# A change to a kernel

A Trainium2 kernel in raw Bass. Each change is traced through the code before it is run; then its result is given, and at the end why.

## The inputs

The reference program's inputs, by name, type and shape:

~~~text
L0_attn_x: float32 [16, 512, 128]
L0_attn_Wq: float32 [128, 128]
L0_attn_Wk: float32 [128, 128]
L0_attn_Wv: float32 [128, 128]
L0_attn_Wo: float32 [128, 128]
L0_attn_W_down_kv: float32 [128, 32]
L0_attn_W_up_k: float32 [32, 128]
L0_attn_W_up_v: float32 [32, 128]
L0_ffn_wq: float32 [128, 128]
L0_ffn_wk: float32 [128, 128]
L0_ffn_wv: float32 [128, 128]
L0_ffn_wo: float32 [128, 128]
L0_ffn_w_router: float32 [128, 8]
L0_ffn_wg: float32 [8, 128, 384]
L0_ffn_wu: float32 [8, 128, 384]
L0_ffn_wd: float32 [8, 384, 128]
L0_ffn_g1: float32 [128]
L0_ffn_g2: float32 [128]
~~~

## The kernel

This version passes the check below. Parts that the changes do not touch are left out, as marked.

~~~python
from contextlib import ExitStack
import numpy as np
import concourse.bass as bass
from concourse import mybir
F32 = mybir.dt.float32
BF16 = mybir.dt.bfloat16
I32 = mybir.dt.int32
ALU = mybir.AluOpType
ACT = mybir.ActivationFunctionType
AX = mybir.AxisListType
P = 128
BATCH, SEQ, D = 16, 512, 128
HEADS, HD = 16, 8
QT = SEQ // P
# ... lines 15 to 21 left out
NEG = -3.0e38
DECAYED, CAUSAL = 1, 2
HEADS_PER_GROUP = 4
GROUPS = HEADS // HEADS_PER_GROUP
UNITS = HEADS_PER_GROUP * QT
# ... lines 27 to 31 left out
Q_UP, K_DOWN, Q_DOWN, K_UP = range(4)
STACKS = {DECAYED: [Q_UP, Q_DOWN, K_DOWN, K_UP], CAUSAL: [Q_UP, K_DOWN]}
SPLIT_AT = {DECAYED: [(1, 6), (1, 9), (2, 2), (2, 6)], CAUSAL: [(1, 12), (2, 7)]}
NEAR_LOADS = 3
FAR_LOADS = 2
MAX_LOADS = {DECAYED: 6, CAUSAL: 3}
PREP_CHAIN = {DECAYED: 2, CAUSAL: 6}
def wait(eng, sem, value):
    if isinstance(value, int) and value <= 0:
        return
    eng.wait_ge(sem, value)
def wait_apart(eng, passed, sem, value):
    wait(eng, sem, value)
    if not isinstance(value, int):
        eng.sem_inc(passed, 1)
def finishing(b, g, par, ka, kp):
    if g < 2:
        return (b - 1, g + 2, 1 - par, kp) if kp else None
    return (b, g - 2, par, ka) if ka else None
def flushed(b, g, par, ka, kp):
    if g < 3:
        return (b - 1, g + 1, 1 - par, kp) if kp else None
    return (b, 0, par, ka) if ka else None
def scored(b, g, par, ka, kp):
    if g == 0:
        return (b - 1, GROUPS - 1, 1 - par, kp) if kp else None
    return (b, g - 1, par, ka) if ka else None
def attention_program(nc, t, decayed, sems, bounded=None):
    batches = decayed + BATCH
    again = "" if decayed else "_again"
    def tensors_before(p, kind):
        return 4 * p if kind == DECAYED else 4 * decayed + 2 * (p - decayed)
    def max_loads(b, g, kind):
        s, n = GROUPS * b + g, GROUPS * decayed
        if kind == DECAYED:
            return 16 * MAX_LOADS[DECAYED] * (s + 1)
        return 16 * (MAX_LOADS[DECAYED] * n + MAX_LOADS[CAUSAL] * (s - n + 1))
    def prep_chain(p, kind):
        return PREP_CHAIN[DECAYED] * (p if kind == DECAYED else decayed) + \
            (0 if kind == DECAYED else PREP_CHAIN[CAUSAL] * (p - decayed))
    def run_stream(eng, body):
        body(-1, 1, None, None, DECAYED if decayed else CAUSAL)
        for kind, first in ((DECAYED, 0), (CAUSAL, decayed)):
            if kind == DECAYED and not decayed:
                continue
            body(first, 0, kind, DECAYED if first else None, kind)
            if first == 0:
                body(1, 1, kind, kind, kind)
                body(2, 0, kind, kind, kind)
                first = 2
            pairs = (BATCH - 2 - first % BATCH) // 2
            with eng.Fori(0, pairs) as i:
                body(2 * i + first + 1, 1, kind, kind, kind)
                body(2 * i + first + 2, 0, kind, kind, kind)
            first += 2 * pairs + 1
            body(first, 1, kind, kind, CAUSAL if kind == DECAYED else None)
        body(batches, 0, None, CAUSAL, None)
    ctx = ExitStack()
    with ctx:
        def sb(name, shape, dt=F32):
            return ctx.enter_context(nc.sbuf_tensor(name + again, shape, dt))
        def pb(name, shape, dt=F32):
# ... lines 94 to 112 left out
        minus_half = sb("minus_half", [P, QT])
        x_in = sb("x_in", [P, QT, D])
        xn = sb("xn", [P, QT, D])
        xr = sb("xr", [P, QT, D])
        x_t = sb("x_t", [P, SEQ])
        y = sb("y", [P, QT, D])
# ... lines 119 to 126 stand in the diff
        y_moments = sb("y_moments", [P, QT, 2])
        rstd = sb("rstd", [P, QT])
        rms = sb("rms", [P, QT])
        small = sb("small", [P, 4, QT])
        y_rstd = sb("y_rstd", [P, QT])
        y_small = sb("y_small", [P, QT])
# ... lines 133 to 139 stand in the diff
        wk = {DECAYED: sb("wk_a", [P, D]), CAUSAL: sb("wk_f", [P, D])}
        wv = {DECAYED: sb("wv_a", [P, D]), CAUSAL: sb("wv_f", [P, D])}
        wo = {DECAYED: sb("wo_a", [P, D]), CAUSAL: sb("wo_f", [P, D])}
        wq_rot = sb("wq_rot", [P, HEADS, HD])
        wk_rot = sb("wk_rot", [P, HEADS, HD])
        ones = sb("ones", [P, 1])
        squares = sb("squares", [P, 2])
        def stacked(par, k):
            return near[par][:, k, :, :] if k < 2 else far[:, k - 2, :, :]
        score_a = [pb(f"score_a{i}", [P, SEQ]) for i in range(2)]
        score_b = [pb(f"score_b{i}", [P, 2 * SEQ]) for i in range(2)]
# ... lines 151 to 156 stand in the diff
        dve_setup = sem("dve_setup")
        pool_setup = sem("pool_setup")
        fold_made = sem("fold_made")
        fold_taken = sem("fold_taken")
        squares_summed = sem("squares_summed")
        ones_loaded = sem("ones_loaded")
# ... lines 163 to 174 left out
        v_made, v_taken = sem("v_made"), sem("v_taken")
# ... lines 176 to 183 left out
        a_scored, a_maxed = sem("a_scored"), sem("a_maxed")
        max_chain = sem("max_chain")
        maxt_made, maxt_taken = sem("maxt_made"), sem("maxt_taken")
        max_rows_loaded = sem("max_rows_loaded")
        b_scored, b_exped, b_masked = sem("b_scored"), sem("b_exped"), sem("b_masked")
        pv_done, pv_taken = sem("pv_done"), sem("pv_taken")
        ot_made, ot_taken = sem("ot_made"), sem("ot_taken")
        inverse_ready = sem("inverse_ready")
        oo_made, oo_taken = sem("oo_made"), sem("oo_taken")
        y_made, y_taken = sem("y_made"), sem("y_taken")
# ... lines 194 to 201 left out
        CONSTS = [(ident, t["ident"]), (g1, t["g1"].rearrange("(d a) -> d a", a=1)),
                  (wq[DECAYED], t["Wq"]), (wo[DECAYED], t["Wo"]),
                  (wq[CAUSAL], t["wq"]), (wk[CAUSAL], t["wk"]), (wv[CAUSAL], t["wv"]),
                  (wo[CAUSAL], t["wo"]), (grow, t["grow" if decayed else "cosines"]),
                  (shrink, t["shrink" if decayed else "sines"]),
# ... lines 207 to 213 left out
        def _(sp):
            for dst, src in () if not decayed else ((wk_in, t["Wk"]), (wv_in, t["Wv"]), (up_k, t["Up_k"]), (up_v, t["Up_v"]),
# ... lines 216 to 221 left out
            for keys in (stacked(0, K_DOWN), stacked(1, K_DOWN), stacked(0, K_UP)):
                sp.dma_start(keys[MAX_ROW:MAX_ROW + 3, :, :],
                             ones3[:, :].unsqueeze(1).to_broadcast([3, HEADS, SEQ])).then_inc(ones_loaded, 16)
            wait_apart(sp, sp_passed, ones_loaded, 48)
            def load_max_rows(grp):
                b, g, par, kind = grp
                s = GROUPS * b + g
                wait_apart(sp, sp_passed, maxt_taken, s + 1)
                h = HEADS_PER_GROUP * g
# ... lines 231 to 237 stand in the diff
                k = STACKS[kind][i]
                dst = t["scratch"][par, k].rearrange("h d n s -> (h d) n s")
                for first, end, part in Q_RUNS if k in (Q_UP, Q_DOWN) else K_RUNS:
                    n = end - first
                    src = parts[:, i, 0:n, :] if k in (Q_UP, Q_DOWN) else \
                        parts[:, i, part:part + 1, :].to_broadcast([P, n, SEQ])
                    sp.dma_start(dst[:, first:end, :], src).then_inc(parts_stored, 16)
            def load_stack(par, k, h0, h1, signal):
                src = t["scratch"][par, k, h0:h1].rearrange("h d n s -> (d n) h s")
                sp.dma_start(stacked(par, k)[0:TERM_ROWS, h0:h1, :], src).then_inc(signal, 16)
            def load_near(p, kind, par):
                wait_apart(sp, sp_passed, parts_stored, 48 * (tensors_before(p, kind) + len(STACKS[kind])))
                wait_apart(sp, sp_passed, b_scored, 64 * (p - 1))
                load_stack(par, Q_UP, 0, HEADS, near_loaded)
                load_stack(par, K_DOWN, 0, HEADS, near_loaded)
                sp.dma_start(stacked(par, Q_UP)[MAX_ROW:MAX_ROW + 3, :, :],
                             zeros3[:, :].unsqueeze(1).to_broadcast([3, HEADS, SEQ])).then_inc(near_loaded, 16)
            def load_far(b, g, par):
                wait_apart(sp, sp_passed, b_scored, 64 * (b - 1) + UNITS * (g + 1))
                wait_apart(sp, sp_passed, far_loaded, 16 * FAR_LOADS * (GROUPS * b + g))
                h = HEADS_PER_GROUP * g
                load_stack(par, Q_DOWN, h, h + HEADS_PER_GROUP, far_loaded)
                load_stack(par, K_UP, h, h + HEADS_PER_GROUP, far_loaded)
            def body(b, par, ka, kp, kn):
                p, q = b + 1, b - 1
                if kn:
                    wait_apart(sp, sp_passed, xn_ready, p)
                    wait_apart(sp, sp_passed, y_ready, b - 1)
                    if kn == CAUSAL and decayed:
                        wait_apart(sp, sp_passed, y_stored, 16 * (p - decayed + 1))
                    src = t["x"][p] if kn == DECAYED else t["x1"][p - decayed]
                    sp.dma_start(x_in[:, :, :], src.rearrange("(t p) d -> p t d", p=P)).then_inc(x_loaded, 16)
                if kn == CAUSAL and ka == DECAYED:
                    wait_apart(sp, sp_passed, k_taken, decayed)
                    sp.dma_start(grow[:, :], t["cosines"]).then_inc(rope_loaded, 16)
                    sp.dma_start(shrink[:, :], t["sines"]).then_inc(rope_loaded, 16)
                if kp:
                    load_max_rows(scored(b, 0, par, ka, kp))
                if ka == DECAYED:
                    load_far(b, 1, par)
                if kn == CAUSAL:
                    wait_apart(sp, sp_passed, xn_ready, p + 1)
                    sp.dma_start(t["ln_x1"][p - decayed].rearrange("(t p) d -> p t d", p=P), xn[:, :, :])\
                      .then_inc(ln_stored, 16)
                if ka:
                    load_max_rows(scored(b, 1, par, ka, kp))
                if ka == DECAYED:
                    load_far(b, 2, par)
                if kp:
                    if kn:
                        wait_apart(sp, sp_passed, xn_ready, p + 1)
                    wait_apart(sp, sp_passed, y_ready, q)
                    if kp == CAUSAL:
                        wait_apart(sp, sp_passed, ln_stored, 16 * (q - decayed + 1))
# ... lines 292 to 302 stand in the diff
                    load_near(p, kn, 1 - par)
                if ka:
                    load_max_rows(scored(b, 3, par, ka, kp))
                if kn == DECAYED:
                    load_far(p, 0, 1 - par)
                if kp:
                    wait_apart(sp, sp_passed, y_ready, q + 1)
                    dst = t["x1"][q] if kp == DECAYED else t["h"][q - decayed]
                    sp.dma_start(dst.rearrange("(t p) d -> p t d", p=P), y[:, :, :]).then_inc(y_stored, 16)
            run_stream(sp, body)
            wait_apart(sp, sp_passed, y_stored, 16 * batches)
            wait_apart(sp, sp_passed, ln_stored, 16 * BATCH)
        @block.tensor
        def _(pe):
            pe.wait_ge(consts_loaded, 16 * len(CONSTS))
            if decayed:
                pe.wait_ge(dve_setup, 3)
                nc.tensor.transpose(bank[:, 0:P], wkv, ident[:, :]).then_inc(fold_made, 1)
                pe.wait_ge(fold_taken, 1)
                nc.tensor.matmul(bank[0:LATENT, 0:P], down, wkv_t, start=True, stop=True).then_inc(fold_made, 1)
                pe.wait_ge(fold_taken, 2)
                nc.tensor.matmul(bank[:, 0:P], down_t, up_k, start=True, stop=True).then_inc(fold_made, 1)
                pe.wait_ge(fold_taken, 3)
                nc.tensor.matmul(bank[:, 0:P], down_t, up_v, start=True, stop=True).then_inc(fold_made, 1)
                pe.wait_ge(fold_taken, 4)
            pe.wait_ge(dve_setup, 8)
            pe.wait_ge(ones_loaded, 48)
            if decayed:
                pe.wait_ge(dve_setup, 9)
# ... lines 332 to 345 stand in the diff
                kt, j = divmod(u, HEADS_PER_GROUP)
                h, n = HEADS_PER_GROUP * g + j, 64 * b + UNITS * g + u
                wait(pe, b_exped, n - 1)
                if u == 0:
                    pe.wait_ge(max_rows_loaded, max_loads(b, g, kind))
                    if kind == DECAYED:
                        pe.wait_ge(far_loaded, 16 * FAR_LOADS * (GROUPS * b + g + 1))
                ps, cut = score_b[u % 2], P * (kt + 1)
                keys = slice(P * kt, cut)
                if kind == DECAYED:
                    nc.tensor.matmul(ps[:, SEQ - cut:SEQ], stacked(par, K_DOWN)[:, h, keys],
                                     stacked(par, Q_UP)[:, h, 0:cut], start=True, stop=True)
                    nc.tensor.matmul(ps[:, SEQ:2 * SEQ - P * kt], stacked(par, K_UP)[:, h, keys],
                                     stacked(par, Q_DOWN)[:, h, P * kt:SEQ], start=True, stop=True)\
                      .then_inc(b_scored, 1)
                else:
                    nc.tensor.matmul(ps[:, SEQ:2 * SEQ - P * kt], stacked(par, K_DOWN)[:, h, keys],
                                     stacked(par, Q_UP)[:, h, P * kt:SEQ], start=True, stop=True)\
                      .then_inc(b_scored, 1)
            def sum_values(grp, kt, m):
                b, g, par, kind = grp
                if m == 0:
                    pe.wait_ge(b_masked, 64 * b + UNITS * g + HEADS_PER_GROUP * (kt + 1))
                if kt == 0 and m == 0:
                    wait(pe, pv_taken, GROUPS * b + g)
                    pe.wait_ge(v_taken, b + 1)
                cut = P * (kt + 1)
                up = (P * kt, SEQ, cut if kind == DECAYED else 0)
# ... lines 374 to 376 left out
                first, end, at = pieces[m]
                for j in range(HEADS_PER_GROUP):
                    slot = HEADS_PER_GROUP * kt + j
                    last = nc.tensor.matmul(
                        heads_sum[32 * j:32 * j + HD + 1, first:end],
                        values[par][:, kt, HEADS_PER_GROUP * g + j, :],
                        probs[:, slot, at:at + end - first],
                        start=(kt == 0 and m == 0), stop=(kt == QT - 1 and m == len(pieces) - 1))
                if m == len(pieces) - 1:
# ... lines 386 to 392 stand in the diff
                for g in range(GROUPS):
                    now, before = finishing(b, g, par, ka, kp), flushed(b, g, par, ka, kp)
                    maxed = scored(b, g, par, ka, kp)
                    for u in range(UNITS):
                        if u == 6 and maxed:
                            s = GROUPS * maxed[0] + maxed[1]
                            take_bank(maxt_taken, s + 1)
                            pe.wait_ge(max_chain, 5 * (s + 1))
                            for qt in range(QT):
                                last = nc.tensor.transpose(
                                    bank_bf[0:3 * HEADS_PER_GROUP, P * qt:P * (qt + 1)],
                                    max_parts[:, qt, :, :].rearrange("p a j -> p (a j)"), ident_bf[:, :])
                            last.then_inc(maxt_made, 1)
                        if u == 10 and before:
                            s = GROUPS * before[0] + before[1]
                            take_bank(ot_taken, s + 1)
                            pe.wait_ge(pv_taken, s + 1)
                            for qt in range(QT):
# ... lines 411 to 417 stand in the diff
                            else:
                                pe.wait_ge(xr_ready, p - decayed + 1)
                            src = xn if kn == DECAYED else xr
# ... lines 421 to 427 stand in the diff
                              .then_inc(q_made, 1)
                        if (g, u) == (1, 8) and kn == CAUSAL:
                            take_bank(qrot_taken, p - decayed + 1)
                            nc.tensor.matmul(bank[:, :], wq_rot[:, :, :].rearrange("p h d -> p (h d)"), x_t[:, :],
                                             start=True, stop=True).then_inc(qrot_made, 1)
                        if (g, u) == (1, 14) and kn:
                            take_bank(k_taken, p + 1)
                            nc.tensor.matmul(bank[:, :], wk[kn][:, :], x_t[:, :], start=True, stop=True)\
                              .then_inc(k_made, 1)
                        if (g, u) == (2, 2) and kn == CAUSAL:
# ... lines 438 to 449 stand in the diff
                            for qt in range(QT):
                                last = nc.tensor.transpose(bank[:, P * qt:P * (qt + 1)],
                                                           o[:, qt, :, :].rearrange("p h d -> p (h d)"), ident[:, :])
                            last.then_inc(oo_made, 1)
                        if (g, u) == (3, 2) and kp:
                            take_bank(y_taken, q + 1)
                            pe.wait_ge(oo_taken, q + 1)
                            for qt in range(QT):
# ... lines 458 to 465 stand in the diff
                            n = QT + (u - 1) // 2
                            sum_values(before, n // 2, n % 2)
                        if now and u in (10, 11, 13, 15):
                            n = (u - 9) // 2
                            sum_values(now, n // 2, n % 2)
            run_stream(pe, body)
        @block.scalar
        def _(act):
            if decayed:
                for n, (dst, src) in enumerate(((wkv_t, bank[:, 0:P]), (down_t, bank[0:LATENT, 0:P]),
                                                (wk[DECAYED][:, :], bank[:, 0:P]), (wv[DECAYED][:, :], bank[:, 0:P]))):
                    act.wait_ge(fold_made, n + 1)
                    nc.scalar.activation(dst, src, ACT.Copy).then_inc(fold_taken, 1)
            def body(b, par, ka, kp, kn):
                p, q = b + 1, b - 1
                for g in range(GROUPS):
                    now, before = finishing(b, g, par, ka, kp), flushed(b, g, par, ka, kp)
                    maxed = scored(b, g, par, ka, kp)
                    for u in range(UNITS):
                        if (g, u) == (3, 3) and kp == DECAYED:
                            act.wait_ge(y_made, q + 1)
                            wait(act, y_stored, 16 * q)
                            nc.scalar.activation(y[:, :, :].rearrange("p t d -> p (t d)"), bank[:, :], ACT.Copy)\
                              .then_inc(y_taken, 1)
                        if now:
                            nb, ng, _, kind = now
                            kt = u // HEADS_PER_GROUP
                            wide = SEQ + P if kind == DECAYED else SEQ - P * kt
                            first = SEQ - P * (kt + 1) if kind == DECAYED else SEQ
                            act.wait_ge(b_scored, 64 * nb + UNITS * ng + u + 1)
                            wait(act, pv_done, 16 * nb + 4 * ng + kt - 3)
                            nc.scalar.activation(probs[:, u, 0:wide], score_b[u % 2][:, first:first + wide],
                                                 ACT.Exp).then_inc(b_exped, 1)
                        if u == 8 and before:
                            s = GROUPS * before[0] + before[1]
                            act.wait_ge(pv_done, QT * (s + 1))
                            wait(act, ot_made, s)
                            nc.scalar.activation(heads_t[:, :], heads_sum[:, :], ACT.Copy).then_inc(pv_taken, 1)
                        if u == 7 and maxed:
# ... lines 505 to 519 stand in the diff
                                nc.scalar.activation(x_t[:, :], bank[:, :], ACT.Copy, scale=g1[:, 0:1])\
                                  .then_inc(xt_taken, 1)
                        if kn:
                            for i, (sg, su) in enumerate(SPLIT_AT[kn]):
                                n = tensors_before(p, kn) + i
                                if (g, u) == (sg, su):
                                    act.wait_ge(scaled_ready, n + 1)
                                    wait(act, parts_stored, 48 * tensors_before(p, kn))
                                    nc.scalar.activation(parts[:, i, 0, :], scaled[:, i, :], ACT.Copy)\
                                      .then_inc(part0_ready, 1)
                                if (g, u) == (sg, su + 2):
# ... lines 531 to 537 stand in the diff
                            nc.scalar.activation(values[1 - par][:, :, :, 0:HD],
                                                 bank[:, :].rearrange("p (t h d) -> p t h d", t=QT, h=HEADS),
# ... lines 540 to 546 stand in the diff
        def _(dve):
            def link(n, ins):
                ins.then_inc(dve_setup, 1)
                dve.wait_ge(dve_setup, n)
            link(1, nc.vector.memset(ones3[:, :], 1.0))
            nc.vector.memset(near[0][:, :, :, :].rearrange("p a h n -> p (a h n)").bitcast(F32), 0.0)
            link(2, nc.vector.memset(far[:, :, 0:HEADS // 2, :].rearrange("p a h n -> p a (h n)").bitcast(F32), 0.0))
            if decayed:
# ... lines 555 to 562 left out
            link(5, nc.vector.tensor_scalar(wq[CAUSAL][:, :], wq[CAUSAL][:, :], HD ** -0.5, None, ALU.mult))
            half = HD // 2
            for rot, w in ((wq_rot, wq[CAUSAL]), (wk_rot, wk[CAUSAL])):
# ... lines 566 to 572 left out
            if decayed:
                nc.vector.memset(ones[:, :], 1.0)
                dve.wait_ge(fold_taken, 4)
                for i, w in enumerate((wq[DECAYED], wk[DECAYED])):
                    last = nc.vector.tensor_tensor_reduce(out=junk[:, i, 0:D], in0=w[:, :], in1=w[:, :], scale=1.0,
# ... lines 578 to 581 left out
                link(10, nc.vector.tensor_copy(squares[0:1, :], score_a[1][0:1, 0:2]))
# ... lines 583 to 585 left out
            def body(b, par, ka, kp, kn):
                p, q = b + 1, b - 1
                for g in range(GROUPS):
                    before = flushed(b, g, par, ka, kp)
                    for u in range(UNITS):
                        if (g, u) == (1, 9) and kn == CAUSAL:
                            dve.wait_ge(qrot_made, p - decayed + 1)
                            nc.vector.tensor_tensor(scaled[:, 2, :], bank[:, :], shrink[:, :], ALU.mult)\
                              .then_inc(qrot_taken, 1)
                        if (g, u) == (1, 15) and kn == DECAYED:
                            dve.wait_ge(k_made, p + 1)
                            nc.vector.tensor_tensor(scaled[:, 2, :], bank[:, :], shrink[:, :], ALU.mult)\
                              .then_inc(scaled_ready, 1)
                        if (g, u) == (2, 1) and kn == DECAYED:
                            nc.vector.tensor_tensor(scaled[:, 3, :], bank[:, :], grow[:, :], ALU.mult)\
# ... lines 601 to 603 left out
                        if (g, u) == (3, 3) and kp == CAUSAL:
                            dve.wait_ge(y_made, q + 1)
                            wait(dve, y_stored, 16 * q)
                            dve.wait_ge(residual_loaded, 16 * (q + 1))
                            nc.vector.tensor_tensor(y[:, :, :].rearrange("p t d -> p (t d)"), bank[:, :],
                                                    residual[:, :, :].rearrange("p t d -> p (t d)"), ALU.add)\
                              .then_inc(y_taken, 1)
                        if ka:
                            j, qt = divmod(u, QT)
                            s = GROUPS * b + g
                            if u == 0:
                                wait_apart(dve, dve_passed, max_chain, 5 * (s - 3))
                            wait_apart(dve, dve_passed, a_scored, 64 * b + UNITS * g + u + 1)
                            if ka == DECAYED:
                                table, op, keys = decay[:, SEQ - P - P * qt:2 * SEQ - P - P * qt], ALU.mult, SEQ
# ... lines 619 to 626 stand in the diff
                            if i == 0:
                                dve.wait_ge(x_loaded, 16 * (p + 1))
                            last = nc.vector.bn_stats(bn[:, i, :], x_in[:, i, :])
                            if i == QT - 1:
                                last.then_inc(bn_done, 1)
                        if (g, u) == (0, 6) and kn:
                            wait_apart(dve, dve_passed, bn_done, p + 1)
                            wait_apart(dve, dve_passed, chain_done, prep_chain(p, kn))
# ... lines 635 to 642 stand in the diff
                                if kn == CAUSAL:
                                    wait(dve, ln_stored, 16 * (p - decayed))
                                    wait(dve, xr_ready, p - decayed)
                            last = nc.vector.tensor_scalar(xn[:, i, :], x_in[:, i, :], moments[:, i, 0:1],
                                                           rstd[:, i:i + 1], ALU.subtract, ALU.mult)
                            if i == QT - 1:
                                last.then_inc(xn_ready, 1)
                        if u == 11 and before:
                            s = GROUPS * before[0] + before[1]
                            dve.wait_ge(ot_made, s + 1)
                            view = bank[:, :].rearrange("p (t j e) -> p t j e", t=QT, j=HEADS_PER_GROUP)
                            inv = inverse[:, :].rearrange("p (t j) -> p t j", t=QT)
                            nc.vector.reciprocal(inv, view[:, :, :, HD]).then_inc(inverse_ready, 1)
                            dve.wait_ge(inverse_ready, s + 1)
                            if before[1] == 0:
                                wait(dve, oo_made, before[0])
                            h = HEADS_PER_GROUP * before[1]
# ... lines 660 to 666 stand in the diff
                                nc.vector.tensor_tensor(scaled[:, 0, :], bank[:, :], grow[:, :], ALU.mult)\
                                  .then_inc(scaled_ready, 1)
                            else:
                                if ka == DECAYED:
                                    dve.wait_ge(rope_loaded, 32)
                                nc.vector.tensor_tensor(scaled[:, 0, :], bank[:, :], grow[:, :], ALU.mult)\
                                  .then_inc(q_taken, 1)
                        if (g, u) == (1, 5) and kn == DECAYED:
                            nc.vector.tensor_tensor(scaled[:, 1, :], bank[:, :], shrink[:, :], ALU.mult)\
# ... lines 676 to 678 left out
                        if (g, u) == (1, 15) and kn == CAUSAL:
                            dve.wait_ge(k_made, p + 1)
                            nc.vector.tensor_tensor(scaled[:, 1, :], bank[:, :], grow[:, :], ALU.mult)\
                              .then_inc(k_taken, 1)
                        if (g, u) == (2, 3) and kn == CAUSAL:
                            dve.wait_ge(krot_made, p - decayed + 1)
                            nc.vector.tensor_tensor(scaled[:, 3, :], bank[:, :], shrink[:, :], ALU.mult)\
# ... lines 686 to 712 left out
                        if (g, u) == (3, 6) and kp == CAUSAL:
# ... lines 714 to 717 left out
        def _(pool):
# ... lines 719 to 724 left out
            def mask(grp, u):
                b, g, _, kind = grp
                kt, j = divmod(u, HEADS_PER_GROUP)
                wait_apart(pool, pool_passed, b_exped, 64 * b + UNITS * g + u + 1)
                tile = probs[:, u, :]
                if kind == DECAYED:
                    low, high = tile[:, P * kt:P * (kt + 1)], tile[:, P * (kt + 1):P * (kt + 2)]
# ... lines 732 to 739 left out
            def split_maxima(grp):
                b, g, _, _ = grp
                s = GROUPS * b + g
                m, rest, rest2 = maxima[:, g, :, :], minus_max[:, 0, :, :], minus_max[:, 1, :, :]
                part = [max_parts[:, :, i, :] for i in range(3)]
                wait_apart(pool, pool_passed, a_maxed, 64 * b + UNITS * (g + 1))
# ... lines 746 to 755 left out
            def body(b, par, ka, kp, kn):
                p, q = b + 1, b - 1
                for g in range(GROUPS):
                    now = finishing(b, g, par, ka, kp)
                    maxed = scored(b, g, par, ka, kp)
                    if maxed:
                        split_maxima(maxed)
                    for u in range(UNITS):
                        if now:
                            mask(now, u)
                        if (g, u) == (0, 6) and kn:
# ... lines 767 to 774 left out
                            if kn == CAUSAL:
# ... lines 776 to 779 left out
                                nc.gpsimd.tensor_tensor(small[:, 2, :], small[:, 1, :], var, ALU.mult)\
                                  .then_inc(chain_done, 1)
                                wait_apart(pool, pool_passed, chain_done, c + 4)
                                nc.gpsimd.tensor_scalar(small[:, 3, :], small[:, 2, :], RMS_EPS, None, ALU.add)\
                                  .then_inc(chain_done, 1)
# ... lines 785 to 791 stand in the diff
                            nc.gpsimd.tensor_tensor(xr[:, :, :], xn[:, :, :],
                                                    rms[:, :].unsqueeze(2).to_broadcast([P, QT, D]), ALU.mult)\
                              .then_inc(xr_ready, 1)
                        if (g, u) == (1, 9) and kn == CAUSAL:
                            wait_apart(pool, pool_passed, qrot_taken, p - decayed + 1)
                            nc.gpsimd.tensor_tensor(scaled[:, 0, :], scaled[:, 0, :], scaled[:, 2, :], ALU.add)\
                              .then_inc(scaled_ready, 1)
                        if (g, u) == (2, 3) and kn == CAUSAL:
                            wait_apart(pool, pool_passed, krot_taken, p - decayed + 1)
# ... lines 801 to 821 left out
def experts_program(nc, t):
    ctx = ExitStack()
    with ctx:
        def sb(name, shape, dt=F32):
            return ctx.enter_context(nc.sbuf_tensor(name, shape, dt))
        def pb(name, shape, dt=F32):
# ... lines 828 to 903 left out
        def _(sp):
# ... lines 905 to 913 left out
            def body(n, par, more):
                real = not (isinstance(n, int) and n < 0)
# ... lines 916 to 929 left out
        def _(pe):
            pe.wait_ge(weights_loaded, 16 * NW)
            def down(n, par, x):
                m = EXPERTS * n + x
                pe.wait_ge(hidden_made, HC * (m + 1))
                wait(pe, down_taken, m - 1)
                for qt in range(QT):
                    for c in range(HC):
                        last = nc.tensor.matmul(down_ps[x % 2][:, qt, :], hidden[x % 2][:, c, P * qt:P * (qt + 1)],
                                                w_down[:, x, c, :], start=(c == 0), stop=(c == HC - 1))
                last.then_inc(down_made, 1)
            def body(n, par, more):
                real = not (isinstance(n, int) and n < 0)
                for x in range(EXPERTS):
                    if x == 2 and more:
                        pe.wait_ge(hn_ready, n + 2)
                        wait(pe, ht_taken, n + 1)
                        for qt in range(QT):
                            last = nc.tensor.transpose(turn_ps[:, P * qt:P * (qt + 1)], hn[:, qt, :], eye[:, :])
                        last.then_inc(ht_made, 1)
                    if x == 4 and more:
                        pe.wait_ge(ht_taken, n + 2)
                        wait(pe, route_a, 2 * (n + 1))
                        for qt in range(QT):
                            last = nc.tensor.matmul(logits[:, qt, :], h_t[1 - par][:, P * qt:P * (qt + 1)],
# ... lines 955 to 960 left out
                    for c in range(HC):
                        k = HC * (EXPERTS * n + x) + c
                        wait(pe, gate_taken, k - 1)
                        nc.tensor.matmul(gate_ps[(HC * x + c) % 2][:, :], w_gate[:, x, P * c:P * (c + 1)],
                                         h_t[par][:, :], start=True, stop=True).then_inc(gate_made, 1)
                        wait(pe, hidden_made, k - 1)
# ... lines 967 to 974 left out
        def _(act):
            act.wait_ge(weights_loaded, 16 * NW)
            def body(n, par, more):
                real = not (isinstance(n, int) and n < 0)
                for x in range(EXPERTS):
                    if x == 2 and more:
                        act.wait_ge(ht_made, n + 2)
                        wait(act, down_made, EXPERTS * n)
                        nc.scalar.activation(h_t[1 - par][:, :], turn_ps[:, :], ACT.Copy, scale=g2[:, 0:1])\
                          .then_inc(ht_taken, 1)
                    if x == 5 and more:
                        act.wait_ge(route_a, 2 * (n + 2))
                        wait(act, route_b, ROUTE * (n + 1))
# ... lines 988 to 990 left out
                    for c in range(HC):
                        k = HC * (EXPERTS * n + x) + c
                        act.wait_ge(gate_made, k + 1)
                        wait(act, hidden_made, k - 1)
# ... lines 995 to 998 left out
        def _(dve):
            dve.wait_ge(weights_loaded, 16 * NW)
            def body(n, par, more):
                real = not (isinstance(n, int) and n < 0)
                def add_up(x):
                    m = EXPERTS * n + x
                    dve.wait_ge(down_made, m + 1)
                    if x == 0:
                        dve.wait_ge(route_b, ROUTE * (n + 1))
                        wait(dve, out_stored, 16 * (n - 1))
                    else:
                        dve.wait_ge(down_taken, m)
                    for qt in range(QT):
                        last = nc.vector.scalar_tensor_tensor(
                            out=acc[par][:, qt, :], in0=down_ps[x % 2][:, qt, :], scalar=weight[par][:, qt, x:x + 1],
                            in1=(h_in if x == 0 else acc)[par][:, qt, :], op0=ALU.mult, op1=ALU.add)
                    last.then_inc(down_taken, 1)
                for x in range(EXPERTS):
# ... lines 1017 to 1063 left out
                    for c in range(HC):
# ... lines 1065 to 1067 left out
                        if c == 0:
                            wait(dve, down_made, EXPERTS * n + x - 1)
# ... lines 1070 to 1090 left out
        def _(pool):
            nc.gpsimd.memset(half[:, :], -0.5).then_inc(half_ready, 1)
            wait_apart(pool, pool_passed, half_ready, 1)
            def body(n, par, more):
                real = not (isinstance(n, int) and n < 0)
# ... lines 1096 to 1120 left out
def clipped_attention_program(nc, t, sems):
    ctx = ExitStack()
    with ctx:
        def sb(name, shape, dt=F32):
            return ctx.enter_context(nc.sbuf_tensor("c_" + name, shape, dt))
        def pb(name, shape, dt=F32):
# ... lines 1127 to 1131 left out
        wq, wk, wv, wo = (sb(name, [P, D]) for name in ("wq", "wk", "wv", "wo"))
# ... lines 1133 to 1137 left out
        x_t, q_t, sum_t, k_t, o_t = (sb(name, [P, SEQ]) for name in ("x_t", "q_t", "sum_t", "k_t", "o_t"))
# ... lines 1139 to 1164 left out
        y_made, y_taken = sem("y_made"), sem("y_taken")
# ... lines 1166 to 1168 left out
        CONSTS = [(ident, t["ident"]), (true_decay, t["true_decay"]), (wq, t["Wq"]), (wk, t["Wk"]), (wv, t["Wv"]),
# ... lines 1170 to 1178 left out
        def _(sp):
# ... lines 1180 to 1209 left out
        def _(pe):
            pe.wait_ge(consts_loaded, 16 * len(CONSTS))
            pe.wait_ge(weights_added, 1)
            def before(b):
# ... lines 1214 to 1218 left out
                nc.tensor.matmul(q_ps[:, :], wq[:, :], x_t[:, :], start=True, stop=True).then_inc(projected, 1)
                nc.tensor.matmul(wide_ps[:, :], wkv[:, :], x_t[:, :], start=True, stop=True).then_inc(projected, 1)
# ... lines 1221 to 1230 left out
            def head(b, h, n):
                pe.wait_ge(head_loaded, 48 * n + 48)
                for qt in range(QT):
                    m = QT * n + qt
                    nc.tensor.matmul(score_ps[:, :], q_h[:, P * qt:P * (qt + 1)], k_h[:, :], start=True, stop=True)\
                      .then_inc(scored, 1)
                    pe.wait_ge(softmax_steps, STEPS * m + STEPS)
                    for kt in range(QT):
                        last = nc.tensor.transpose(turn_ps[:, P * kt:P * (kt + 1)], probs[:, P * kt:P * (kt + 1)],
# ... lines 1240 to 1242 left out
                    for kt in range(QT):
                        last = nc.tensor.matmul(o_ps[:, qt, :], probs_t[:, kt, :], v_h[:, kt, :],
                                                start=(kt == 0), stop=(kt == QT - 1))
                last.then_inc(head_summed, 1)
            def after(b):
# ... lines 1248 to 1252 left out
                for i in range(QT):
                    last = nc.tensor.matmul(wide_ps[:, P * i:P * (i + 1)], o_t[:, P * i:P * (i + 1)], wo[:, :],
                                            start=True, stop=True)
                last.then_inc(y_made, 1)
            each_batch(pe, before, head, after)
        @block.scalar
        def _(act):
            def before(b):
                act.wait_ge(turned, 2 * b + 1)
                nc.scalar.activation(x_t[:, :], turn_ps[:, :], ACT.Copy).then_inc(turn_taken, 1)
                flat_v = v[:, :, :].rearrange("p t d -> p (t d)")
                for i, (dst, src) in enumerate(((q_t[:, :], q_ps[:, :]), (sum_t[:, :], wide_ps[:, :]),
# ... lines 1265 to 1267 left out
                    nc.scalar.activation(dst, src, ACT.Copy).then_inc(projection_taken, 1)
            def head(b, h, n):
                for qt in range(QT):
                    m = QT * n + qt
# ... lines 1272 to 1274 left out
                    nc.scalar.activation(probs_t[:, :, :].rearrange("p t k -> p (t k)"), turn_ps[:, :], ACT.Copy)\
                      .then_inc(turned_taken, 1)
                act.wait_ge(head_summed, n + 1)
                nc.scalar.activation(o_h[:, :, :], o_ps[:, :, :], ACT.Copy).then_inc(head_taken, 1)
            def after(b):
                act.wait_ge(turned, 2 * b + 2)
                nc.scalar.activation(o_t[:, :], turn_ps[:, :], ACT.Copy).then_inc(turn_taken, 1)
                act.wait_ge(y_made, b + 1)
                nc.scalar.activation(y[:, :, :].rearrange("p t d -> p (t d)"), wide_ps[:, :], ACT.Copy)\
# ... lines 1284 to 1286 left out
        def _(dve):
            dve.wait_ge(consts_loaded, 16 * len(CONSTS))
            nc.vector.tensor_tensor(wkv[:, :], wk[:, :], wv[:, :], ALU.add).then_inc(weights_added, 1)
# ... lines 1290 to 1306 left out
            def head(b, h, n):
                for qt in range(QT):
                    m = QT * n + qt
# ... lines 1310 to 1317 left out
                    nc.vector.tensor_tensor(probs[:, :], probs[:, :],
                                            true_decay[:, SEQ - P - P * qt:2 * SEQ - P - P * qt], ALU.mult)\
# ... lines 1320 to 1339 left out
        def _(pool):
# ... lines 1341 to 1354 left out
    for name, shape in (("kept_q", (D, SEQ)), ("kept_k", (D, SEQ)), ("kept_v", (SEQ, D)), ("kept_o", (SEQ, D))):
# ... lines 1356 to 1364 left out
_NAMES = {"L0_attn_x": "x", "L0_attn_Wq": "Wq", "L0_attn_Wk": "Wk", "L0_attn_Wv": "Wv", "L0_attn_Wo": "Wo",
          "L0_attn_W_down_kv": "Down", "L0_attn_W_up_k": "Up_k", "L0_attn_W_up_v": "Up_v",
          "L0_ffn_wq": "wq", "L0_ffn_wk": "wk", "L0_ffn_wv": "wv", "L0_ffn_wo": "wo",
          "L0_ffn_w_router": "w_router", "L0_ffn_wg": "wg", "L0_ffn_wu": "wu", "L0_ffn_wd": "wd",
          "L0_ffn_g1": "g1", "L0_ffn_g2": "g2"}
def tables():
# ... lines 1371 to 1378 left out
    causal[:, SEQ - P:] = np.where(rows[None, :] > rows[:, None], NEG, 0.0)
# ... lines 1380 to 1400 left out
~~~

## The check

Each version is built for the chip and then run in the instruction-level simulator with its race detector on. The run must end, and the outputs must be finite and agree with the reference within bounds. A version can fail by a data race, a semaphore race, a deadlock, NaN or inf, wrong values, a read of memory that it has not written, or a refusal by the build. The simulator fills memory that was never written with NaN and refuses most reads of bytes that still belong to an earlier tile.

## Change 1, to the kernel above

~~~diff
--- before.py
+++ after.py
@@ -119,8 +119,8 @@
         residual = x_in
         heads_t = sb("heads_t", [P, SEQ])
         o = sb("o", [P, QT, HEADS, HD])
-        o_t = x_t
-        junk = sb("junk", [P, 2, SEQ], BF16)
+        o_t = sb("o_t", [P, SEQ])
+        junk = sb("junk", [P, 4, SEQ], BF16)
         bn = sb("bn", [P, QT, 6])
         moments = sb("moments", [P, QT, 2])
         y_bn = sb("y_bn", [P, QT, 6])
@@ -133,7 +133,7 @@
         maxima = sb("maxima", [P, GROUPS, QT, HEADS_PER_GROUP])
         minus_max = sb("minus_max", [P, 2, QT, HEADS_PER_GROUP])
         max_parts = sb("max_parts", [P, QT, 3, HEADS_PER_GROUP], BF16)
-        max_t = sb("max_t", [3 * HEADS_PER_GROUP, SEQ], BF16)
+        max_t = [sb(f"max_t{i}", [3 * HEADS_PER_GROUP, SEQ], BF16) for i in range(2)]
         inverse = sb("inverse", [P, UNITS])
         g1 = sb("g1", [P, 1])
         wq = {DECAYED: sb("wq_a", [P, D]), CAUSAL: sb("wq_f", [P, D])}
@@ -151,6 +151,11 @@
         heads_sum = pb("heads_sum", [P, SEQ])
         bank = pb("bank", [P, SEQ])
         bank_bf = bank[:, :].bitcast(BF16)
+        def a_bank(b, g, u, ka, kp):
+            if ka == DECAYED or (kp == DECAYED and g < 2):
+                return score_a[u % 2], 2
+            first = kp == DECAYED and g == 2 and u < 2
+            return (score_a + [s[:, 0:SEQ] for s in score_b])[u % 4], 2 if first else 4
         sp_passed, dve_passed, pool_passed = sem("sp_passed"), sem("dve_passed"), sem("pool_passed")
         consts_loaded = sem("consts_loaded")
         wkv_loaded = sem("wkv_loaded")
@@ -231,7 +236,7 @@
                 for q in (Q_UP, Q_DOWN)[:1 if kind == CAUSAL else 2]:
                     for i in range(3):
                         sp.dma_start(stacked(par, q)[MAX_ROW + i:MAX_ROW + i + 1, h:h + HEADS_PER_GROUP, :],
-                                     max_t[HEADS_PER_GROUP * i:HEADS_PER_GROUP * (i + 1), :])\
+                                     max_t[g % 2][HEADS_PER_GROUP * i:HEADS_PER_GROUP * (i + 1), :])\
                           .then_inc(max_rows_loaded, 16)
             def store_parts(p, kind, par, i):
                 wait_apart(sp, sp_passed, part2_ready, tensors_before(p, kind) + i + 1)
@@ -292,11 +297,13 @@
                     src = t["x"][q] if kp == DECAYED else t["ln_x1"][q - decayed]
                     sp.dma_start(residual[:, :, :], src.rearrange("(t p) d -> p t d", p=P))\
                       .then_inc(residual_loaded, 16)
-                if kn:
-                    for i in range(len(STACKS[kn])):
-                        store_parts(p, kn, 1 - par, i)
+                n = len(STACKS[kn]) if kn else 0
+                for i in range(n // 2):
+                    store_parts(p, kn, 1 - par, i)
                 if ka:
                     load_max_rows(scored(b, 2, par, ka, kp))
+                for i in range(n // 2, n):
+                    store_parts(p, kn, 1 - par, i)
                 if ka == DECAYED:
                     load_far(b, 3, par)
                 if kn:
@@ -332,14 +339,15 @@
                 nc.tensor.matmul(score_a[1][0:1, 0:2], ones[:, :], squares[:, :], start=True, stop=True)\
                   .then_inc(squares_summed, 1)
                 pe.wait_ge(dve_setup, 10)
-            def score_for_max(b, par, kind, g, u):
+            def score_for_max(b, par, kind, kp, g, u):
                 j, qt = divmod(u, QT)
                 h, n = HEADS_PER_GROUP * g + j, 64 * b + UNITS * g + u
-                wait(pe, a_maxed, n - 1)
+                ps, ring = a_bank(b, g, u, kind, kp)
+                wait(pe, a_maxed, n + 1 - ring)
                 if g == 0 and u == 0:
                     pe.wait_ge(near_loaded, 16 * NEAR_LOADS * (b + 1))
                 keys = SEQ if kind == DECAYED else P * (qt + 1)
-                nc.tensor.matmul(score_a[u % 2][:, 0:keys], stacked(par, Q_UP)[:, h, P * qt:P * (qt + 1)],
+                nc.tensor.matmul(ps[:, 0:keys], stacked(par, Q_UP)[:, h, P * qt:P * (qt + 1)],
                                  stacked(par, K_DOWN)[:, h, 0:keys], start=True, stop=True).then_inc(a_scored, 1)
             def score_minus_max(grp, u):
                 b, g, par, kind = grp
@@ -386,7 +394,7 @@
                     last.then_inc(pv_done, 1)
             def body(b, par, ka, kp, kn):
                 p, q = b + 1, b - 1
-                free = [(ot_taken, 4 * b - 3) if kp else (v_taken, b + 1) if ka else (fold_taken, 4 if decayed else 0)]
+                free = [(v_taken, b + 1) if ka else (ot_taken, 4 * b - 3) if kp else (fold_taken, 4 if decayed else 0)]
                 def take_bank(taken, value):
                     wait(pe, *free[0])
                     free[0] = (taken, value)
@@ -411,7 +419,7 @@
                                 last = nc.tensor.transpose(bank[:, P * qt:P * (qt + 1)],
                                                            heads_t[:, P * qt:P * (qt + 1)], ident[:, :])
                             last.then_inc(ot_made, 1)
-                        if (g, u) == (0, 14) and kn:
+                        if (g, u) == (0, 15) and kn:
                             take_bank(xt_taken, p + 1)
                             if kn == DECAYED:
                                 pe.wait_ge(xn_ready, p + 1)
@@ -421,7 +429,7 @@
                             for qt in range(QT):
                                 last = nc.tensor.transpose(bank[:, P * qt:P * (qt + 1)], src[:, qt, :], ident[:, :])
                             last.then_inc(xt_made, 1)
-                        if (g, u) == (1, 2) and kn:
+                        if (g, u) == (1, 3) and kn:
                             take_bank(q_taken, p + 1)
                             pe.wait_ge(xt_taken, p + 1)
                             nc.tensor.matmul(bank[:, :], wq[kn][:, :], x_t[:, :], start=True, stop=True)\
@@ -438,12 +446,6 @@
                             take_bank(krot_taken, p - decayed + 1)
                             nc.tensor.matmul(bank[:, :], wk_rot[:, :, :].rearrange("p h d -> p (h d)"), x_t[:, :],
                                              start=True, stop=True).then_inc(krot_made, 1)
-                        if (g, u) == (2, 8) and kn:
-                            take_bank(v_taken, p + 1)
-                            for kt in range(QT):
-                                last = nc.tensor.matmul(bank[:, P * kt:P * (kt + 1)], x_t[:, P * kt:P * (kt + 1)],
-                                                        wv[kn][:, :], start=True, stop=True)
-                            last.then_inc(v_made, 1)
                         if (g, u) == (2, 14) and kp:
                             take_bank(oo_taken, q + 1)
                             pe.wait_ge(ot_taken, GROUPS * b)
@@ -458,8 +460,14 @@
                                 last = nc.tensor.matmul(bank[:, P * qt:P * (qt + 1)], o_t[:, P * qt:P * (qt + 1)],
                                                         wo[kp][:, :], start=True, stop=True)
                             last.then_inc(y_made, 1)
+                        if (g, u) == (3, 14) and kn:
+                            take_bank(v_taken, p + 1)
+                            for kt in range(QT):
+                                last = nc.tensor.matmul(bank[:, P * kt:P * (kt + 1)], x_t[:, P * kt:P * (kt + 1)],
+                                                        wv[kn][:, :], start=True, stop=True)
+                            last.then_inc(v_made, 1)
                         if ka:
-                            score_for_max(b, par, ka, g, u)
+                            score_for_max(b, par, ka, kp, g, u)
                         if now:
                             score_minus_max(now, u)
                         if before and u in (1, 3, 5, 7):
@@ -505,15 +513,14 @@
                             mb, mg, _, kind = maxed
                             s = GROUPS * mb + mg
                             act.wait_ge(maxt_made, s + 1)
-                            if not (isinstance(mb, int) and s == 0):
-                                kb = DECAYED if isinstance(mb, int) and s <= GROUPS * decayed else kind
-                                act.wait_ge(max_rows_loaded, max_loads(mb, mg - 1, kb))
-                            nc.scalar.activation(max_t[:, :], bank_bf[0:3 * HEADS_PER_GROUP, 0:SEQ], ACT.Copy)\
+                            if not (isinstance(mb, int) and s < 2):
+                                kb = DECAYED if isinstance(mb, int) and s <= GROUPS * decayed + 1 else kind
+                                act.wait_ge(max_rows_loaded, max_loads(mb, mg - 2, kb))
+                            nc.scalar.activation(max_t[mg % 2][:, :], bank_bf[0:3 * HEADS_PER_GROUP, 0:SEQ], ACT.Copy)\
                               .then_inc(maxt_taken, 1)
-                        if (g, u) == (0, 15) and kn:
+                        if (g, u) == (1, 0) and kn:
                             act.wait_ge(xt_made, p + 1)
                             wait(act, v_made, p)
-                            wait(act, y_made, b - 1)
                             if kn == DECAYED:
                                 nc.scalar.activation(x_t[:, :], bank[:, :], ACT.Copy).then_inc(xt_taken, 1)
                             else:
@@ -531,7 +538,7 @@
                                     act.wait_ge(rest_ready, n + 1)
                                     nc.scalar.activation(parts[:, i, 1, :], scaled[:, i, :], ACT.Copy)\
                                       .then_inc(part1_ready, 1)
-                        if (g, u) == (2, 9) and kn:
+                        if (g, u) == (3, 15) and kn:
                             act.wait_ge(v_made, p + 1)
                             wait(act, pv_done, 16 * b)
                             act.wait_ge(dve_setup, 8)
@@ -540,7 +547,7 @@
                                                  ACT.Copy).then_inc(v_taken, 1)
                         if (g, u) == (2, 15) and kp:
                             act.wait_ge(oo_made, q + 1)
-                            act.wait_ge(v_made, min(p + 1, batches) if isinstance(p, int) else p + 1)
+                            wait(act, y_made, q)
                             nc.scalar.activation(o_t[:, :], bank[:, :], ACT.Copy).then_inc(oo_taken, 1)
             run_stream(act, body)
         @block.vector
@@ -619,8 +626,9 @@
                             else:
                                 keys = P * (qt + 1)
                                 table, op = causal[:, SEQ - keys:SEQ], ALU.add
+                            ps, _ = a_bank(b, g, u, ka, kp)
                             nc.vector.tensor_tensor_reduce(
-                                out=junk[:, u % 2, 0:keys], in0=score_a[u % 2][:, 0:keys], in1=table, scale=1.0, scalar=NEG,
+                                out=junk[:, u % 4, 0:keys], in0=ps[:, 0:keys], in1=table, scale=1.0, scalar=NEG,
                                 op0=op, op1=ALU.max, accum_out=maxima[:, g, qt, j:j + 1]).then_inc(a_maxed, 1)
                         if g == 0 and 2 <= u < 2 + QT and kn:
                             i = u - 2
@@ -635,8 +643,8 @@
                             for i in range(QT):
                                 last = nc.vector.bn_aggr(moments[:, i, :], bn[:, i, :])
                             last.then_inc(moments_ready, 1)
-                        if g == 0 and 8 <= u < 8 + QT and kn:
-                            i = u - 8
+                        if g == 0 and 9 <= u < 9 + QT and kn:
+                            i = u - 9
                             if i == 0:
                                 wait_apart(dve, dve_passed, chain_done, prep_chain(p, kn) + 2)
                                 wait(dve, xt_made, p)
@@ -660,7 +668,7 @@
                             nc.vector.tensor_tensor(o[:, :, h:h + HEADS_PER_GROUP, :], view[:, :, :, 0:HD],
                                                     inv.unsqueeze(3).to_broadcast([P, QT, HEADS_PER_GROUP, HD]),
                                                     ALU.mult).then_inc(ot_taken, 1)
-                        if (g, u) == (1, 3) and kn:
+                        if (g, u) == (1, 4) and kn:
                             dve.wait_ge(q_made, p + 1)
                             wait(dve, part2_ready, tensors_before(p, kn))
                             if kn == DECAYED:
@@ -785,7 +793,7 @@
                                 wait_apart(pool, pool_passed, chain_done, c + 5)
                                 nc.gpsimd.tensor_tensor(rms[:, :], small[:, 3, :], minus_half[:, :], ALU.pow)\
                                   .then_inc(chain_done, 1)
-                        if (g, u) == (0, 11) and kn == CAUSAL:
+                        if (g, u) == (0, 12) and kn == CAUSAL:
                             wait_apart(pool, pool_passed, chain_done, prep_chain(p, kn) + 6)
                             wait_apart(pool, pool_passed, xn_ready, p + 1)
                             wait_apart(pool, pool_passed, xt_made, p)
~~~

### Trace

1. Hunks in order.
- `o_t` gets its own buffer (was `x_t`); `junk` goes from 2 to 4 slots.
- `max_t` becomes two buffers.
- `a_bank` is new: it picks `score_a` or the first bank of `score_b`, and a ring of 2 or 4.
- SP reads `max_t[g % 2]`; the second half of `store_parts` moves behind `load_max_rows(scored(b, 2))`.
- PE `score_for_max` uses `a_bank` and waits `a_maxed` at n + 1 - ring.
- PE initial `free` order is changed; the x transpose moves to (0,15), q to (1,3), v from (2,8) to (3,14).
- ACT: `max_t` wait is now two groups back; the `x_t` copy moves to (1,0) without its `y_made` wait; the v copy moves to (3,15); the `o_t` copy waits `y_made` q instead of `v_made`.
- DVE: `a_bank`, `junk` u%4, xn at 9..12, q scaling at (1,4). Pool: xr at (0,12).

2. `o_t`. ACT writes it at (2,15) after `oo_made` q+1 and `wait(act, y_made, q)`. The previous reader is the y matmul of batch q-1, whose increment makes `y_made` q. For q=0 there is no reader and the wait is skipped. `x_t` is no longer overwritten by o, so dropping its `y_made` wait leaves its readers q, k, rotations and v. ACT waits `v_made` p at (1,0); v is the last of them, and the Trainium skill's tensor page states that matmuls complete in program order. Closed.

3. `max_t`. Could ACT overwrite a buffer whose DMA still reads it? Group s uses buffer s%2 (four groups per batch keep parity), so s-2 is the previous user. ACT waits `max_loads(mb, mg - 2, kb)`, the count through s-2. With decayed=16, s=64 gives 96*63 and s=65 gives 96*64: both take kind DECAYED by `s <= GROUPS * decayed + 1`. s=66 gives 96*64+48. Those groups lie in body(16), where b is an int; the loop starts with s=67. Right values.

4. Can increments of s-1 stand in for missing ones of s-2? The Trainium skill's DMA page warns of exactly this for two DMAs on one semaphore. ACT first waits `maxt_made` s+1, made by PE at slot s+1, u=6. At u=0 of that slot PE ran `score_minus_max` for group s-1 and waited `max_loads` of s-1, e.g. s=2: slot 3 finishes group 1 and waits 192. Group 2's DMAs are gated by `maxt_taken` 3, still in the future, so 192 can only mean both groups landed. For s=0 and 1 the buffers are fresh. In the last body, slot 0 has maxed (b-1,3) and finishing (b-1,2): same relation. Each wait is met by one set of increments.

5. SP order. DECAYED stores 0 and 1 come from splits (1,6) and (1,9); then `maxt_taken` of slot 2, u=7; then stores 2 and 3 from (2,2) and (2,6). CAUSAL: store 0 from (1,12), then the rows, then store 1 from (2,7). No split waits for a store of its own batch: ACT waits 48*`tensors_before(p, kn)`. PE needs the rows of (b,1) only at (3,0). `load_near` still waits for all stores. No cycle.

6. `a_bank` in steady CAUSAL. Tiles go to `score_a[0]`, `score_a[1]`, then columns 0:512 of `score_b[0]` and `score_b[1]`. Each `score_b` is 4 KiB per partition, two banks; the slice is the first. The minus-max scores write `ps[:, SEQ:2 * SEQ - P * kt]` and ACT reads from `SEQ`: the second bank. DVE and ACT therefore meet in no bank. Tile n waits `a_maxed` n-3, which includes tile n-4, the last user of its bank. At n=3 the wait is skipped and `score_b[1]` is fresh.

7. Transition, body(16), kp DECAYED. For g=0,1 the decayed finishing groups use both banks of `score_b`, and the ring is 2 on `score_a`. At g=2, u=0 and 1 use `score_a` with wait n-1, covering (1,14) and (1,15). u=2 writes the first bank of `score_b[0]`, last read by exp (15,3) u=14. At (2,0) `score_minus_max` waited `b_exped` 1024-1=1023, covering u=14. u=3 writes `score_b[1]`; (2,1) waited 1024, covering u=15. The A matmul of u=2 stands after both. u=4 waits n-3, which covers u=0. The DVE passes the same `(b, g, u, ka, kp)`, so it picks the same bank. With decayed=0 the first body has kp None and ring 4 throughout. Holds.

8. `junk`. What orders reuse of its slots on the DVE? `a_scored` of tile n implies `a_maxed` n-3 at ring 4, so tile n-4, the prior user of slot u%4, is complete. At ring 2 it implies still more. At (2,2) of body 16 the prior user is (1,14), exactly n-4. Covered.

9. Bank chain. Body b with kn ends with v at (3,14), `v_taken` b+2; the next body starts with `v_taken` (b+1)+1, the same number. The final body has ka None, and its predecessor has kn None: its last taker is ot at (3,10), s=4(b-1), `ot_taken` 4b-3. Body -1 starts from `fold_taken`, and body 0 from `v_taken` 1. Within a body: maxt (0,6), ot (0,10), xt (0,15), q (1,3), maxt (1,6); then (2,6), (2,10), oo (2,14), y (3,2), maxt (3,6), ot (3,10), v (3,14). ACT and DVE takers follow in the same order: xt (1,0), q (1,4)/(1,5), v (3,15). The bank is never shared unordered.

10. v. ACT at (3,15) writes `values[1 - par]` after `pv_done` 16*b, the end of batch b-1's sums, flushed in slot 2. The first read of the new values is in slot 2 of the next body, after `v_taken`. Fine.

11. Shifted preparation. DVE xn i=3 is at u=12, after its u=11 block waiting `ot_made` from PE (0,10). Pool at (0,12) then waits `xn_ready`, and PE at (0,15) waits `xr_ready`. PE up to u=14 needs nothing from this: its sum at 13 wants 8 masks, and Pool has 13 by then. ACT at (1,0) waits for the exp of PE (1,0), which precedes PE (1,3). That score wants the rows of the group from SP's first `load_max_rows`. No loop.

12. Space grows by 2048 + 2048 + 1024 = 5120 bytes per partition. The full total cannot be formed because allocation lines are left out; the visible large buffers leave room. PSUM is unchanged at 2+4+1+1=8 banks.

13. The riskiest new access is the PE write into `score_b[0]`'s first bank at body 16, (2,2); it is closed by `wait(pe, b_exped, n - 1)` at (2,0). The next is `max_t` reuse, closed by PE's `max_rows_loaded` wait ahead of `maxt_made`. No fault is found, so the forecast is a pass, with residual doubt about left-out lines.

Verdict before the run: it passes the check (chance of passing: 88 in 100).

### Result

The version passed the check.

## Why change 1 passed

A near version failed with a data race:

~~~text
RaceCondition: Single-core race (core 0)
WRITE(junk) without proper synchronization with prior op WRITE(junk) which is DVE instruction #2795, but this WRITE is only synchronized with DVE instructions through #2794.
Prior Instruction I-12079 : DVE TENSOR_TENSOR_REDUCE_ADD_MAX wait:S[a_scored]>=1057 out=[dt.bfloat16@junk_set:[[1024, 128], [1, 128]], dt.float32@maxima_set+32:[[64, 128], [1, 1]]] in=[dt.float32@score_a0_set:[[512, 128], [1, 128]], dt.float32@causal_set+384:[[512, 128], [1, 128]], -300000000000000000000000000000000000000, 1] isa_opcode=174 verify=True op_name=TENSOR_TENSOR_REDUCE_ADD_MAX rd1_en=True subdim=0 shape=CustomDveShape.TTSS imm2=0.0 row=3 perf_max=0 stateful=False 
[cut]
~~~

From that version to this one:

~~~diff
--- before.py
+++ after.py
@@ -121,5 +121,5 @@
         o = sb("o", [P, QT, HEADS, HD])
         o_t = sb("o_t", [P, SEQ])
-        junk = sb("junk", [P, 2, SEQ], BF16)
+        junk = sb("junk", [P, 4, SEQ], BF16)
         bn = sb("bn", [P, QT, 6])
         moments = sb("moments", [P, QT, 2])
@@ -629,5 +629,5 @@
                             ps, _ = a_bank(b, g, u, ka, kp)
                             nc.vector.tensor_tensor_reduce(
-                                out=junk[:, u % 2, 0:keys], in0=ps[:, 0:keys], in1=table, scale=1.0, scalar=NEG,
+                                out=junk[:, u % 4, 0:keys], in0=ps[:, 0:keys], in1=table, scale=1.0, scalar=NEG,
                                 op0=op, op1=ALU.max, accum_out=maxima[:, g, qt, j:j + 1]).then_inc(a_maxed, 1)
                         if g == 0 and 2 <= u < 2 + QT and kn:
~~~

The tightest place is the scratch output of the max reduction. `a_bank` deepens the ring to 4, so PE scores tile n after `wait(pe, a_maxed, n + 1 - ring)`, which is `a_maxed` n-3. DVE's `a_scored` wait then proves only tiles through n-4 complete. `out=junk[:, u % 4, 0:keys]` reuses a slot after four tiles, exactly that distance.

The near version kept `u % 2`. Its message names a prior write waiting `S[a_scored]>=1057`: 64*16 + 16*2 + 0 + 1, tile 1056, body 16, (2,0), slot 0. The message does not name the later write; it is likely (2,2), tile 1058. PE let that tile go at `a_maxed` 1055, and tile 1057, still at ring 2, at 1056. So these waits order DVE through tile 1055. Between tiles 1055 and 1056 DVE also runs the `k_taken` product of (1,15), and PE waits for that `k_taken` in `take_bank(krot_taken, p - decayed + 1)` at (2,2), ahead of tile 1058. DVE is thus ordered up to the instruction before tile 1056, which fits "only synchronized with DVE instructions through #2794".

In the original kernel, `wait(pe, a_maxed, n - 1)` covered tile n-2, so two slots sufficed. The rule, that two DVE writes of the same bytes need proper synchronization, comes from the message. The Trainium skill's VectorE page says the DRAIN does not make a same-engine read-after-write safe, but states nothing for two writes. Whether the chip would be harmed was not run; the printed lines show no reader of `junk` among these reductions.

The trace in hindsight. Step 8 decided it: ring 4 proves tile n-4, and slot `u % 4` was last used by n-4; at (2,2) that is 1058-4 = 1054, tile (1,14). The near run breaks at this spot with two slots. Step 13 nevertheless ranked `score_b[0]` and `max_t` as riskiest, and not `junk`.

Step 9's list of bank users skips (1,8), (1,10), (1,14) and (2,2), whose positions this change leaves alone. Step 12 rested on left-out lines: growth is 2048 + 2048 + 1024 = 5120 bytes, and the room was assumed. The pass settles that doubt for the build, and the queue-order and deadlock questions for the simulator only.

To carry over. When a change deepens the ring of tiles between a producer and VectorE, check every buffer VectorE writes per tile, discarded outputs included: unless another wait or an explicit drain orders the reuse, its reuse distance must not be shorter than the distance the producer's wait now proves.
